# Weight preparation before the recurrence: splitting work among ScalarE, VectorE and GpSimd, and staging the first expert weight loads

A Trainium2 kernel in raw Bass, reviewed for correctness before it was run.

## The reference

~~~python
import numpy as np
import jax
import jax.numpy as jnp
def _softmax(x, axis=-1):
    return jax.nn.softmax(x, axis=axis)
def _gelu(x):
    return jax.nn.gelu(x, approximate=True)
def _silu(x):
    return jax.nn.silu(x)
def _sigmoid(x):
    return jax.nn.sigmoid(x)
def _layernorm(x, axis=-1, eps=1e-05):
    m = jnp.mean(x, axis=axis, keepdims=True)
    v = jnp.var(x, axis=axis, keepdims=True)
    return (x - m) / jnp.sqrt(v + eps)
def _scatter_add(tgt, idx, src, axis=0):
    return tgt.at[idx].add(src)
def _segment_sum(src, seg, n):
    return jax.ops.segment_sum(src, seg, n)
kernel_name = 'mk_adaln_ffn_d1_seqx_r4_936328'
def setup_inputs(seed: int=0):
    np.random.seed(seed)
    _w = jnp.asarray
    def _rec_inputs():
        import jax
        import jax.numpy as jnp
        _rk = jax.random.key(seed)
        x = -1.394e-06 + 0.9999 * jax.random.normal(jax.random.fold_in(_rk, 1), (16, 256, 512), jnp.float32)
        _lenS = 256 - jax.random.randint(jax.random.fold_in(_rk, 7), (16,), 0, max(1, 256 // 4) + 1, jnp.int32)
        _lenS2 = 256 - jax.random.randint(jax.random.fold_in(_rk, 8), (16,), 0, max(1, 256 // 4) + 1, jnp.int32)
        cond_2048 = -0.00499425 + 1.0058 * jax.random.normal(jax.random.fold_in(_rk, 11), (16, 512), jnp.float32)
        return (x, cond_2048)
    x, cond_2048 = _rec_inputs()
    def _L0_cond_setup():
        import jax, jax.numpy as jnp
        import numpy as np
        B, T, D = (16, 128, 512)
        key = jax.random.key(seed)
        k0, k1, k2, k3 = jax.random.split(key, 4)
        scale = 1.0 / np.sqrt(D)
        return {'initial_state': jax.random.normal(k0, (B, D), jnp.float32), 'inputs': jax.random.normal(k1, (B, T, D), jnp.float32), 'W_ih': jax.random.normal(k2, (D, 3 * D), jnp.float32) * scale, 'W_hh': jax.random.normal(k3, (D, 3 * D), jnp.float32) * scale, 'b_ih': jnp.zeros((3 * D,), jnp.float32), 'b_hh': jnp.zeros((3 * D,), jnp.float32)}
    _L0_cond_all = _L0_cond_setup()
    _L0_cond_in = {k: v for k, v in _L0_cond_all.items() if k in ('W_ih', 'W_hh', 'b_ih', 'b_hh')}
    del _L0_cond_all
    def _L0_ffn_setup():
        import jax, jax.numpy as jnp
        import numpy as np
        TOP_K = 2
        key = jax.random.key(seed)
        ks = jax.random.split(key, 5)
        B, T, D, E, H = (4, 512, 512, 8, 352)
        s = 1.0 / np.sqrt(D)
        sh = 1.0 / np.sqrt(H)
        return {'x': jax.random.normal(ks[0], (B, T, D), dtype=jnp.float32), 'Wg': jax.random.normal(ks[1], (E, D), dtype=jnp.float32) * s, 'W1': jax.random.normal(ks[2], (E, H, D), dtype=jnp.float32) * s, 'W2': jax.random.normal(ks[3], (E, H, D), dtype=jnp.float32) * s, 'W3': jax.random.normal(ks[4], (E, D, H), dtype=jnp.float32) * sh}
    _L0_ffn_all = _L0_ffn_setup()
    _L0_ffn_in = {k: v for k, v in _L0_ffn_all.items() if k in ('Wg', 'W1', 'W2', 'W3')}
    del _L0_ffn_all
    return {'x': x, 'cond_2048': cond_2048, 'L0_cond_W_ih': _L0_cond_in['W_ih'], 'L0_cond_W_hh': _L0_cond_in['W_hh'], 'L0_cond_b_ih': _L0_cond_in['b_ih'], 'L0_cond_b_hh': _L0_cond_in['b_hh'], 'L0_ffn_Wg': _L0_ffn_in['Wg'], 'L0_ffn_W1': _L0_ffn_in['W1'], 'L0_ffn_W2': _L0_ffn_in['W2'], 'L0_ffn_W3': _L0_ffn_in['W3']}
def reference(x, cond_2048, L0_cond_W_ih, L0_cond_W_hh, L0_cond_b_ih, L0_cond_b_hh, L0_ffn_Wg, L0_ffn_W1, L0_ffn_W2, L0_ffn_W3):
    import jax
    import jax.numpy as jnp
    def _L0_cond_ref(initial_state, inputs, W_ih, W_hh, b_ih, b_hh):
        import jax, jax.numpy as jnp
        import numpy as np
        B, T, D = (16, 128, 512)
        def cell(h, x):
            gi = x @ W_ih + b_ih
            gh = h @ W_hh + b_hh
            i_r, i_z, i_n = jnp.split(gi, 3, axis=-1)
            h_r, h_z, h_n = jnp.split(gh, 3, axis=-1)
            r = jax.nn.sigmoid(i_r + h_r)
            z = jax.nn.sigmoid(i_z + h_z)
            n = jnp.tanh(i_n + r * h_n)
            h_new = (1.0 - z) * n + z * h
            return (h_new, h_new)
        xs = jnp.swapaxes(inputs, 0, 1)
        _, hs = jax.lax.scan(cell, initial_state, xs)
        return jnp.swapaxes(hs, 0, 1)
    def _L0_ffn_ref(x, Wg, W1, W2, W3):
        import jax, jax.numpy as jnp
        import numpy as np
        TOP_K = 2
        E = Wg.shape[0]
        scores = jnp.einsum('btd,ed->bte', x, Wg)
        topk_s, topk_i = jax.lax.top_k(scores, TOP_K)
        probs = jax.nn.softmax(topk_s, axis=-1)
        onehot = (topk_i[..., None] == jnp.arange(E)).astype(x.dtype)
        w = jnp.einsum('btk,btke->bte', probs, onehot)
        y = jnp.zeros_like(x)
        for e in range(E):
            h = jax.nn.silu(jnp.einsum('btd,hd->bth', x, W1[e])) * jnp.einsum('btd,hd->bth', x, W2[e])
            y = y + w[..., e:e + 1] * jnp.einsum('bth,dh->btd', h, W3[e])
        return y
    x = x + _L0_ffn_ref(_L0_cond_ref(cond_2048, x, L0_cond_W_ih, L0_cond_W_hh, L0_cond_b_ih, L0_cond_b_hh), L0_ffn_Wg, L0_ffn_W1, L0_ffn_W2, L0_ffn_W3)
    return x
_drawn_inputs = setup_inputs
def setup_inputs(seed=0):
    import zlib
    import numpy as np
    out = dict(_drawn_inputs(seed))
    spreads = {'L0_cond_b_ih': (0.0, 0.1), 'L0_cond_b_hh': (0.0, 0.323)}
    factors = {'cond_2048': 3.616}
    for name, (base, spread) in spreads.items():
        noise = np.random.default_rng([zlib.crc32(name.encode()), seed]).standard_normal(out[name].shape)
        drawn = base * np.exp(spread * noise) if base else spread * noise
        out[name] = jnp.asarray(drawn.astype(out[name].dtype))
    for name, factor in factors.items():
        out[name] = (out[name] * factor).astype(out[name].dtype)
    return out
~~~

## The kernel before

This version passed the check below.

Parts that the change does not touch are left out, as marked.

~~~python
import itertools
from collections import namedtuple
from contextlib import ExitStack
import concourse.bass as bass
from concourse import mybir
F32 = mybir.dt.float32
F32R = mybir.dt.float32r
F16 = mybir.dt.float16
I32 = mybir.dt.int32
U32 = mybir.dt.uint32
ALU = mybir.AluOpType
ACT = mybir.ActivationFunctionType
AX_X = mybir.AxisListType.X
RMAX = bass.bass_isa.ReduceOp.max
P = 128
def gru_moe_kernel(nc, x_feat, x_tok, h0_feat, w_hh, b_feat, w_gate, w_units, w_inproj, out):
    CHUNKS, _, K, CHUNK_TOK = x_feat.shape
    B = h0_feat.shape[2]
    D = K * P
    M = 3 * K
    E = w_gate.shape[2]
    UNITS = w_units.shape[0]
    HE = UNITS * P // E
    WI = w_inproj.shape[0]
    MW = M // WI
    NTOK = CHUNKS * CHUNK_TOK
    T = NTOK // B
    BS = 4
    BTOK = BS * B
    UNITS_X = NTOK // P
    GS = P // B
    GROUPS = NTOK // P
    CAP = NTOK
    SLOTS = CAP // P
    DUMMY = E * SLOTS
    TILES = (2 * NTOK + E * (P - 1)) // P
    FULL = -((E * (P - 1) - 2 * NTOK) // P)
    NOBODY = 1 << 20
    HB = 3
    PARTS = ((0, 0), (0, 1), (1, 0))
    assert GS == 8 and E == 8 and HE == 352 and TILES == 71 and FULL == 57
    FIRST = 52
    CYCLE = 4
    MAIN_TILES = (T - FIRST) // CYCLE
    MAG_AT = ((-1, -1, 0), (1, 2, 6), (7, 8, 12), (13, 14, 18), (19, 20, 24), (25, 26, 30), (31, 32, 32),
              (41, 40, 39))
    HIGH_AT = tuple((6 * e + 3, 6 * e + 4, 6 * e + 5) for e in range(6)) + ((36, 37, 38), (44, 46, 48))
    ORDER = ((0, 1, 2),) * 6 + ((0, 2, 1), (1, 0, 2))
    LOW_AT = tuple(tuple((6 * e + 4 + 2 * i, 6 * e + 5 + 2 * i) for i in range(3)) for e in range(5))
    LOW_AT += (((34, 34), (35, 35), (36, 36)), ((37, 37), (38, 38), (39, 39)), ((45, 45), (47, 47), (49, 49)))
    RAW_SLOT = (7, 5, 6, 7, 5, 6, 7, 7)
    RAW_AFTER = {3: 0, 4: 1, 5: 2, 6: 3}
    LAST_RAW_AT = (39, 38, 20)
    def lows(e, w):
        return 6 * e + 2 * (ORDER[e].index(w) + 1)
    OUT_ROWS = (64,) * 28 + (96,) * 24
    assert sum(OUT_ROWS) == NTOK and len(OUT_ROWS) == FIRST
    def base(j):
        return FIRST + CYCLE * j
    def stage(j):
        return (j + 7) // 2 if j < FULL else GROUPS
    BLOCKS = T // BS
    EARLY = 12
    HALF, GATE = M // 2, M // 3
    Batch = namedtuple("Batch", "block wide first last bank at")
    Taken = namedtuple("Taken", "block first last batch half at")
    WIDE = 7
    BATCHES = [Batch(0, 0, 0, HALF, 0, -1), Batch(0, 0, HALF, M, 1, -1)]
# ... lines 69 to 80 left out
    MADE = [sum(b.block <= i for b in BATCHES) for i in range(BLOCKS)]
    TAKEN = []
# ... lines 83 to 99 left out
    LATE_X = GS * (WIDE - 1)
# ... lines 101 to 124 left out
    LAST = GROUPS - 1
# ... lines 126 to 141 left out
    ROUTED_BEFORE_A, BATCH_BEFORE_B, B_BEFORE_BATCH = {}, {}, {}
    routed, odd_batch, tile_b, tile_a = 0, 1, 0, 0
    A_BEFORE_R = {}
# ... lines 145 to 158 left out
    GRU = "R HN R_HN N_PRE Z N_H Z_NH H_HI H_NEW H_LO".split()
    FFN = "GATE HID MAG EXP UP_SCALE DOWN_SCALE HID_LO".split()
    ROUTE = "SCORE TOP INDEX INDEX_F HOT_0 HOT_1 PAIRS GAP RANK COUNT PICK POS POS_I BASE".split()
# ... lines 162 to 170 left out
    WCOLS = UP3 + 2 * HB * D
    SLOT = WCOLS // 2
    RAW2, RAW3 = K * HE, 2 * K * HE
    with ExitStack() as ctx:
        def sb(name, shape, dt=F32):
            return ctx.enter_context(nc.sbuf_tensor(name, shape, dt))
        def ps(name, shape, dt=F32):
            return ctx.enter_context(nc.psum_tensor(name, shape, dt))
        def sem(name):
            return ctx.enter_context(nc.semaphore(name))
# ... lines 181 to 208 left out
        spare = wexp[:].rearrange("p e n -> p (e n)").bitcast(F32)
        def place(slot, lo, hi):
            return spare[:, slot * SLOT + lo:slot * SLOT + hi]
        whh_raw = spare[:, 0:K * M * P].rearrange("p (k m) -> p k m", k=K)
        square = place(4, 0, 2 * P).rearrange("p (a b) -> p a b", a=2)
        filler = place(4, 2 * P, 2 * P + 2 * (DUMMY + 1))
        WORK = 4 * D
# ... lines 216 to 218 left out
            cols[0] += n
            return work[:, cols[0] - n:cols[0]]
        ysc_0 = part(D)
        sig = part(HE)
        hid = part(HE)
        hidT = part(HB * P).bitcast(F16).rearrange("p (c t) -> p c t", t=P)
        mag_junk = sig.bitcast(F16)[:, 0:HE]
        hid16 = sb("hid16", [P, 2, HB * P], F16)
        prep_junk = xgt[:, 0:MW * K * P]
        late = wih[:].rearrange("p a b n -> p (a b n)")
        def late_slot(i):
            return late[:, 2 * D * i:2 * D * (i + 1)]
        xg = (xgt[:, 0:2 * D],) + tuple(late_slot(i) for i in range(4))
        xT = tuple(v.rearrange("p (c t) -> p c t", t=P) for v in (xgt[:, 2 * D:4 * D],
                                                                 *(late_slot(i) for i in range(4, 7))))
        ysc = (ysc_0,) + tuple(late_slot(i).bitcast(F32) for i in (7, 8))
        hidTs = (hidT,) + tuple(late_slot(i)[:, 0:2 * HB * P].rearrange("p (c t) -> p c t", t=P)
                                for i in (9, 10))
        hid16s = (hid16, late_slot(11)[:, 0:2 * HB * P].rearrange("p (i n) -> p i n", i=2))
        def x_slot(j):
            return 0 if j < MAIN_TILES else 1 + (j - MAIN_TILES) % 3
        def g_slot(j):
            return 0 if j < MAIN_TILES else 1 + (j - MAIN_TILES) % 4
        def t_slot(j):
            return 0 if j < MAIN_TILES else 1 + (j - MAIN_TILES) % 2
        def h_slot(j):
            return 0 if j < MAIN_TILES else (j - MAIN_TILES) % 2
        def y_slot(j):
            return 0 if j < MAIN_TILES else (j + 1 - MAIN_TILES) % 3
        asum = sb("asum", [P, 2])
        hexp = sb("hexp", [P, 1])
        hscale = sb("hscale", [P, 1])
        yscale = sb("yscale", [P, 2])
        xrow = sb("xrow", [P, 2 * D], F16)
        score = sb("score", [P, E])
        top = sb("top", [P, 8])
        top_i = sb("top_i", [P, 8], U32)
        top_f = sb("top_f", [P, 2])
        hot = sb("hot", [P, 2, E])
# ... lines 258 to 266 left out
        RING = 12
# ... lines 268 to 300 left out
        h_tok = nc.dram_tensor("h_tok", [NTOK, 2 * D], F16, kind="Internal").ap()
        meta = nc.dram_tensor("meta", [(DUMMY + 1) * P, 2], F32, kind="Internal").ap()
# ... lines 303 to 312 left out
        BATCH_BANKS = (gi_ps, b_ps, gi2_ps)
        GI_BATCHES = len(BATCHES)
        def route_ps(g):
            return a_ps if g < LAST else gi_ps
        small_loaded = sem("small_loaded")
        whh_loaded = [sem(f"whh_loaded_{k}") for k in range(K)]
        x_loaded = sem("x_loaded")
        wi_loaded = [sem(f"wi_loaded_{p}") for p in range(WI)]
        raw_loaded = [[sem(f"raw_loaded_{e}_{w}") for w in range(3)] for e in range(E)]
        filled = sem("filled")
        meta_filled = sem("meta_filled")
        out_ready = sem("out_ready")
        consts = sem("consts")
        setup = sem("setup")
        whh_mag = sem("whh_mag")
        whh_scaled = sem("whh_scaled")
        whh_hi = sem("whh_hi")
        wi_mag = sem("wi_mag")
        h_measured = sem("h_measured")
        h_turned = sem("h_turned")
        h_topped = sem("h_topped")
        h_spread = sem("h_spread")
        wi_measured = sem("wi_measured")
        wi_turned = sem("wi_turned")
        wi_topped = sem("wi_topped")
        wi_spread = sem("wi_spread")
        wi_scaled = sem("wi_scaled")
        wi_hi = sem("wi_hi")
        wi_lo = sem("wi_lo")
# ... lines 342 to 395 left out
        SC_W, SC_H, SC_G, SC_PW, SC_PH, SC_PG, SC_IH, SC_INV, SC_GAP = range(9)
        SC_SEED, SC_MINUS = 10, 11
        bhn = bias[:, 1, 2 * K:M].unsqueeze(2).to_broadcast([P, K, B])
        def scale(i):
            return sc[:, i:i + 1]
        def inverse(j, i):
# ... lines 402 to 412 left out
        def weights(e, w, i):
            at, size = ((UP1, UP2 // 2), (UP2, UP2 // 2), (UP3, HB * D))[w]
            return wexp[:, bass.ds(e, 1), at + i * size:at + (i + 1) * size]
        def wi_raw(p):
            n = MW * K * P
            return spare[:, 2 * SLOT + p * n:2 * SLOT + (p + 1) * n]
        RAW_DMAS = [[16 * n for n in (u, u, HB)] for u in
                    (((e + 1) * HE - 1) // P - e * HE // P + 1 for e in range(E))]
        TURNED = y_ps[0:3, 0:P]
        SPREAD = y_ps[:, P:P + 3]
        X_TURNED = gi_ps[0:1, HALF * BTOK:HALF * BTOK + P]
        X_SPREAD = gi_ps[:, 0:1]
        ACT_HIGHS = 2
        N_CONSTS, N_SETUP = 15, 58
        block = ctx.enter_context(nc.Block())
        @block.sync
        def _(sp):
# ... lines 430 to 434 left out
            def load_unit(e, w, i):
                got = raw_loaded[e][w]
                if w < 2:
# ... lines 438 to 440 left out
                    sp.dma_start(up[:, :, lo - e * HE:hi - e * HE],
                                 w_units[u][:, w * K * P:(w + 1) * K * P].rearrange("p (c h) -> p c h", h=P)
                                 [:, :, lo - u * P:hi - u * P]).then_inc(got, 16)
                    return
                rows = w_units.rearrange("u p n -> (u p) n")[:, 2 * K * P:3 * K * P]
                n = min(P, HE - i * P)
                sp.dma_start(raw_in(e, 2)[0:n, i * D:(i + 1) * D],
                             rows[e * HE + i * P:e * HE + i * P + n]).then_inc(got, 16)
            def load_units(e, w, lo=0, hi=None):
                units = range(RAW_DMAS[e][w] // 16)
                for i in units[lo:hi]:
                    load_unit(e, w, i)
            def load_raw(t):
                for e, before in RAW_AFTER.items():
                    for i, w in enumerate(ORDER[before]):
                        if t == LOW_AT[before][i][1] + 1:
                            sp.wait_ge(prep_lo, lows(before, w))
                            load_units(e, w, 0, 2)
                        elif t == LOW_AT[before][i][1] + 2:
                            load_units(e, w, 2)
                if t == LAST_RAW_AT[2]:
                    load_units(E - 1, 2)
                elif t == LAST_RAW_AT[1]:
                    sp.wait_ge(prep_lo, lows(E - 2, 0))
                    load_units(E - 1, 1)
                elif t == LAST_RAW_AT[0]:
                    sp.wait_ge(prep_lo, lows(E - 2, 2))
# ... lines 468 to 516 left out
            sp.dma_start(bias[:], b_feat).then_inc(small_loaded, 16)
            sp.dma_start(wg_raw[:], w_gate).then_inc(small_loaded, 16)
            for k in range(K):
                sp.dma_start(whh_raw[:, k], w_hh[:, k]).then_inc(whh_loaded[k], 16)
            for p in range(WI):
                sp.dma_start(wi_raw(p), w_inproj[p]).then_inc(wi_loaded[p], 16)
            sp.wait_ge(wi_loaded[WI - 1], 16)
            load_x(1)
            sp.wait_ge(consts, 2)
            for e in range(3):
                for w in range(3):
                    load_units(e, w)
            sp.wait_ge(filled, 1)
            sp.dma_start(meta.rearrange("(p n) c -> p (n c)", p=P), filler[:]).then_inc(meta_filled, 16)
            for t in range(T):
                if t < FIRST:
                    sp.wait_ge(gh_ready, 3 * t + 1)
                if t % GS == (4 if t < LATE_X else 2) and t // GS + 2 < UNITS_X:
                    load_x(t // GS + 2)
                load_raw(t)
                if t % GS == 1 and t >= GS:
# ... lines 538 to 565 left out
            take_up(MAIN_TILES + 5)
            take_up(MAIN_TILES + 6)
            for j in range(MAIN_TILES + 4, TILES):
                turn_gathered(j)
                if j + 3 < TILES:
                    take_up(j + 3)
        @block.gpsimd
        def _(pool):
            G = nc.gpsimd
            n_list = [0]
            def chain(ins):
                n_list[0] += 1
                ins.then_inc(list_ops, 1)
                pool.wait_ge(list_ops, n_list[0])
            def gather(j):
                pool.wait_ge(mt_loaded[j % RING], 16 * (j // RING + 1))
                there = min(stage(j), LAST) + 1
                pool.wait_ge(h_stored, 16 * there)
                if j - 4 >= MAIN_TILES:
                    pool.wait_ge(gathered_turned[j % 4], 16 * (j // 4))
                elif j >= MAIN_TILES:
                    pool.wait_ge(gi_mm, GI_BATCHES)
                elif j:
                    pool.wait_ge(gathered_turned[(j - 1) % 4], 16 * ((j - 1) // 4 + 1))
                else:
                    pool.wait_ge(prep_mag, 3 * E)
                pool.indirect_dma_start(
                    out=xg[g_slot(j)], out_offset=None, in_=h_tok[0:there * P],
                    in_offset=bass.IndirectOffsetOnAxis(ap=mt[:, j % RING, 0:1].bitcast(I32), axis=0),
                    bounds_check=there * P - 1, oob_is_err=False).then_inc(x_gathered[j % 4], 16)
            def add_rows(j):
                pool.wait_ge(y_taken, j + 1)
                if j:
                    pool.wait_ge(y_added, 16 * j)
                else:
                    pool.wait_ge(out_ready, 16 * len(OUT_ROWS))
                pool.indirect_dma_start(
                    out=out, out_offset=bass.IndirectOffsetOnAxis(ap=mt[:, j % RING, 0:1].bitcast(I32), axis=0),
                    in_=ysc[y_slot(j)], in_offset=None, compute_op=ALU.add,
                    bounds_check=NTOK - 1, oob_is_err=False).then_inc(y_added, 16)
            def append(g, i):
                pool.wait_ge(route_ops, route(g, "POS_I"))
                pool.wait_ge(probs, 2 * (g + 1))
                if g == 0:
                    pool.wait_ge(meta_filled, 16)
                pool.indirect_dma_start(
                    out=meta, out_offset=bass.IndirectOffsetOnAxis(ap=pos_i[:, i:i + 1], axis=0),
                    in_=meta_sb[:, g, i], in_offset=None,
                    bounds_check=DUMMY * P - 1, oob_is_err=False).then_inc(meta_stored, 16)
            def grow(g):
                grown = scan[:, 0, E + 1:2 * E + 1]
                if g < GROUPS:
                    pool.wait_ge(route_ops, route(g, "COUNT"))
                    chain(G.tensor_tensor(fill[:], fill[:], count[:], ALU.add))
                    chain(G.tensor_scalar(grown, fill[:], float(P), None, ALU.is_ge))
# ... lines 621 to 648 left out
            chain(G.iota(filler[:].rearrange("p (n c) -> p n c", c=2)[:, :, 0:1].bitcast(I32),
                         pattern=[[0, DUMMY + 1], [0, 1]], base=NOBODY, channel_multiplier=0))
            pool.sem_inc(filled, 1)
            for raw in [raw_in(e, 2) for e in (0, 1, 2, 7)]:
                chain(G.memset(raw[HE - (HB - 1) * P:P, (HB - 1) * D:HB * D], 0.0))
            chain(G.memset(scan[:], 0.0))
            chain(G.memset(fill[:], 0.0))
            chain(G.memset(tiles[:], 0.0))
            chain(G.memset(taken[:], float(DUMMY)))
            chain(G.iota(meta_sb[:, :, :, 0:1].rearrange("p g i c -> p g (i c)").bitcast(I32),
                         pattern=[[P, GROUPS], [0, 2]], base=0, channel_multiplier=1))
            pool.sem_inc(consts, 1)
            for t in range(T):
                if t == T - 4:
                    pool.wait_ge(gh_ready, behind_n(t))
                    gather(MAIN_TILES)
                    gather(MAIN_TILES + 1)
                for j in range(MAIN_TILES):
                    if t == base(j) - 3:
                        pool.wait_ge(gh_ready, behind_n(t))
                        gather(j)
                    elif t == base(j) + 8:
                        pool.wait_ge(gh_ready, behind_n(t))
                        add_rows(j)
                g, s = divmod(t - GS, GS)
                if g >= 0 and s == 5 - (g == LAST - 1):
                    pool.wait_ge(gh_ready, behind_n(t))
                    append(g, 0)
                    if g == LAST - 1:
                        append(g, 1)
                    grow(g)
                elif 1 <= g and s == 1:
                    pool.wait_ge(gh_ready, behind_n(t))
                    append(g - 1, 1)
            gather(MAIN_TILES + 2)
# ... lines 684 to 696 left out
            for j in range(TILES - 5, TILES):
                add_rows(j)
            pool.wait_ge(y_added, 16 * TILES)
        @block.scalar
        def _(act):
            S = nc.scalar
            def x_magnitude(u):
# ... lines 704 to 708 left out
                S.activation(xrow[:, 0:K * P], x_raw[:].rearrange("p k t -> p (k t)"), ACT.Abs,
                             accum_out=x_sum[:]).then_inc(x_mag, 1)
            def x_high(u):
                act.wait_ge(x_scaled, u + 1)
                act.wait_ge(gi_mm, MADE[2 * u - 1])
                S.activation(xs[:, 0], x_raw[:], ACT.Copy, scale=x_sc[:]).then_inc(x_hi, 1)
            def wi_magnitude(p):
                act.wait_ge(wi_loaded[p], 16)
                if p:
                    act.wait_ge(wi_mag, p)
                else:
                    act.wait_ge(whh_mag, K)
                S.activation(prep_junk, wi_raw(p), ACT.Abs, accum_out=wi_sum[:, p:p + 1]).then_inc(wi_mag, 1)
            def wi_high(p):
                act.wait_ge(wi_scaled, 1)
                S.activation(wih[:, p, 0], wi_raw(p), ACT.Copy, scale=wi_sc[:]).then_inc(wi_hi, 1)
            n_mag = [0]
            def measure(e, w):
                act.wait_ge(raw_loaded[e][w], RAW_DMAS[e][w])
                if e:
                    act.wait_ge(prep_measured, e + 1)
                if n_mag[0]:
                    act.wait_ge(prep_mag, n_mag[0])
                else:
                    act.wait_ge(wi_mag, WI)
                raw = raw_in(e, w)
                S.activation(xgt[:, 0:raw.shape[1]], raw, ACT.Abs, accum_out=prep_sum[:, w:w + 1]
                             ).then_inc(prep_mag, 1)
                n_mag[0] += 1
            def prep(t):
                for e in range(E):
                    for w in range(3):
                        if t == MAG_AT[e][w]:
                            measure(e, w)
                    if t in HIGH_AT[e]:
                        i = HIGH_AT[e].index(t)
                        w = ORDER[e][i]
                        act.wait_ge(prep_scale, e + 1)
                        if i == 0:
                            if e == 0:
                                act.wait_ge(setup, N_SETUP)
                            elif e == 2:
                                act.wait_ge(wi_lo, WI)
                            elif e == 4:
                                act.wait_ge(meta_filled, 16)
                        if e in (5, 6):
                            act.wait_ge(prep_lo, lows(e - 1, w))
                        elif e == 7:
                            act.wait_ge(prep_lo, 6 * e + 2 * i)
                        S.activation(split_out(e, w, 0), raw_in(e, w), ACT.Copy,
                                     scale=prep_sc[:, e % 2, w:w + 1]).then_inc(prep_hi, 1)
            def seed(gh, values, seeded):
                S.activation(gh[:], values.unsqueeze(2).to_broadcast([P, K, 2, B]), ACT.Copy,
                             scale=scale(SC_SEED)).then_inc(seeded, 1)
            def gi_of(t, gate):
                i, at = t // BS, t % BS * B
# ... lines 765 to 767 left out
            def gru_acts(t):
                act.wait_ge(gru_ops, gru(t, "R"))
                S.activation(rs[:], rpre[:], ACT.Sigmoid, scale=scale(SC_INV)).then_inc(sig_r, 1)
                if t + 1 < T:
                    seed(gr_ps, gi_of(t + 1, 0), r_seeded)
# ... lines 773 to 777 left out
                act.wait_ge(gru_ops, gru(t, "Z"))
                S.activation(zs[:], zpre[:], ACT.Sigmoid, scale=scale(SC_MINUS)).then_inc(sig_z, 1)
                if t + 1 < T:
                    seed(gz_ps, gi_of(t + 1, 1), z_seeded)
            def gate_sigmoid(j):
                act.wait_ge(a_mm, j + 1)
                act.wait_ge(tsc_loaded[j % 8], 16 * (j // 8 + 1))
                if j:
                    act.wait_ge(hid_mag, j)
                S.activation(sig[:], a_ps[:, 0:HE], ACT.Sigmoid, scale=inverse(j, 0)).then_inc(sig_a, 1)
            def magnitude(j):
                act.wait_ge(ffn_ops, ffn(j, "HID"))
# ... lines 790 to 820 left out
            def probabilities(g):
                act.wait_ge(route_ops, route(g, "GAP"))
                for i in range(2):
                    S.activation(meta_sb[:, g, i, 1:2], gap[:], ACT.Sigmoid,
                                 scale=sc[:, SC_GAP + i:SC_GAP + i + 1]).then_inc(probs, 1)
            act.wait_ge(setup, 1)
            S.activation(opening[:], iota_e[:, 0:1], ACT.Sigmoid)
            x_magnitude(0)
            for k in range(K):
                act.wait_ge(whh_loaded[k], 16)
                if k:
                    act.wait_ge(whh_mag, k)
                S.activation(prep_junk, whh_raw[:, k], ACT.Abs, accum_out=mags[:, k:k + 1]).then_inc(whh_mag, 1)
            wi_magnitude(0)
            act.wait_ge(whh_scaled, 1)
            for k in range(ACT_HIGHS):
                S.activation(whh[:, 0, k], whh_raw[:, k], ACT.Copy, scale=scale(SC_W)).then_inc(whh_hi, 1)
                wi_magnitude(k + 1)
            for p in range(ACT_HIGHS + 1, WI):
                wi_magnitude(p)
            for p in range(1, WI - 1):
                wi_high(p)
            measure(0, 0)
            wi_high(WI - 1)
            x_magnitude(1)
            measure(0, 1)
            act.wait_ge(setup, N_SETUP)
            act.wait_ge(gates_open, 1)
            seed(gr_ps, gi_of(0, 0), r_seeded)
            seed(gn_ps, bhn, n_seeded)
            seed(gz_ps, gi_of(0, 1), z_seeded)
            for t in range(T):
                gru_acts(t)
# ... lines 854 to 887 left out
        def _(dve):
            V = nc.vector
            n_setup = [0]
            def chain(ins):
                n_setup[0] += 1
                ins.then_inc(setup, 1)
                dve.wait_ge(setup, n_setup[0])
            def exponents(bits, exp, sums):
                chain(V.tensor_scalar(bits, sums.bitcast(I32), 0x7F800000, None, ALU.bitwise_and))
                return V.tensor_scalar(exp, bits, 2.0 ** -23, 87.0, ALU.mult, ALU.max)
# ... lines 898 to 904 left out
            def x_measure(u):
                dve.wait_ge(x_mag, u + 1)
                if u:
                    dve.wait_ge(x_turned, u)
                exponents(x_bits[:], x_exp[:], x_sum[:]).then_inc(x_measured, 1)
            def x_largest(u):
                dve.wait_ge(x_turned, u + 1)
# ... lines 912 to 921 left out
            def x_low(u):
                dve.wait_ge(x_hi, u + 1)
                V.scalar_tensor_tensor(out=xs[:, 1], in0=x_raw[:], scalar=x_sc[:], in1=xs[:, 0],
                                       op0=ALU.mult, op1=ALU.subtract).then_inc(x_lo, 1)
            def wi_scale():
                dve.wait_ge(wi_mag, WI)
                chain(V.tensor_reduce(wi_most[:], wi_sum[:], AX_X, ALU.max))
                exponents(prep_bits[:, 0:1], prep_exp[:, 0:1], wi_most[:]).then_inc(wi_measured, 1)
                dve.wait_ge(wi_turned, 1)
                largest(prep_top, prep_diag, TURNED[0:1], 1).then_inc(wi_topped, 1)
                dve.wait_ge(wi_spread, 1)
                scales(wi_pw[:], wi_sc[:], SPREAD[:, 0:1])
                dve.sem_inc(wi_scaled, 1)
            def wi_low(p):
                if p:
                    dve.wait_ge(wi_hi, p)
                V.scalar_tensor_tensor(out=wih[:, p, 1], in0=wi_raw(p), scalar=wi_sc[:], in1=wih[:, p, 0],
                                       op0=ALU.mult, op1=ALU.subtract).then_inc(wi_lo, 1)
            def take_batch(n):
                i, first, last, batch, half, _ = TAKEN[n]
                width = BTOK * (1 + BATCHES[batch].wide)
                made = BATCH_BANKS[BATCHES[batch].bank][:, 0:(last - first) * width]
                dve.wait_ge(gi_mm, batch + 1)
                V.scalar_tensor_tensor(
                    out=gi[:, i % 3, first:last],
                    in0=made.rearrange("p (m t) -> p m t", t=width)[:, :, half * BTOK:(half + 1) * BTOK],
                    scalar=gi_inv[:, i // 2 % 2:i // 2 % 2 + 1],
                    in1=gi_bias[:, first:last].unsqueeze(2).to_broadcast([P, last - first, BTOK]),
                    op0=ALU.mult, op1=ALU.add).then_inc(gi_taken, 1)
            def low_halves(t):
                for e in range(E):
# ... lines 953 to 956 left out
            def low(e, i, w, part):
# ... lines 958 to 960 left out
                V.scalar_tensor_tensor(out=split_out(e, w, 1)[:, at], in0=raw_in(e, w)[:, at],
                                       scalar=prep_sc[:, e % 2, w:w + 1], in1=split_out(e, w, 0)[:, at],
                                       op0=ALU.mult, op1=ALU.subtract).then_inc(prep_lo, 1)
            def gru_step(t):
                now, new = t % 2, (t + 1) % 2
# ... lines 966 to 1003 left out
            def expert_measure(e):
                dve.wait_ge(prep_mag, 3 * (e + 1))
                exponents(prep_bits[:], prep_exp[:], prep_sum[:]).then_inc(prep_measured, 1)
            def expert_largest(e):
                dve.wait_ge(prep_turned, e + 2)
# ... lines 1009 to 1048 left out
            def behind_z(t):
# ... lines 1050 to 1053 left out
                if g >= 0 and t < BS * EARLY:
                    if s == 3:
                        number(g)
                    elif s == 4:
                        pair(g)
            def route_op(g, name, ins, wait=True):
                ins.then_inc(route_ops, 1)
                if wait:
# ... lines 1062 to 1152 left out
            x_scale(0)
            exponents(prep_bits[:, 0:2], prep_exp[:, 0:2], mags[:, 5:7]).then_inc(h_measured, 1)
            V.tensor_scalar(xs[:, 0], x_raw[:], x_sc[:], None, ALU.mult).then_inc(x_hi, 1)
            dve.wait_ge(h_turned, 1)
            largest(prep_top, prep_diag, TURNED[0:2], 2).then_inc(h_topped, 1)
            x_low(0)
            dve.wait_ge(h_spread, 1)
            scales(sc[:, SC_PH:SC_PG + 1], sc[:, SC_H:SC_G + 1], SPREAD[:, 0:2])
            chain(V.tensor_scalar(scale(SC_IH), scale(SC_PH), 2.0 ** -14, None, ALU.mult))
            chain(V.tensor_scalar(h_now[:, 0], h_now[:, 1], scale(SC_H), None, ALU.mult))
            first = h_parts(2 * GS - 1)
            chain(V.tensor_copy(first[:, :, 0], h_now[:, 0]))
            chain(V.tensor_tensor(first[:, :, 1], h_now[:, 0], first[:, :, 0], ALU.subtract))
            chain(V.tensor_scalar(scale(SC_GAP), scale(SC_PG), 2.0 ** -14, scale(SC_IH), ALU.mult, ALU.mult))
            chain(V.tensor_scalar(scale(SC_GAP + 1), scale(SC_GAP), -1.0, None, ALU.mult))
            chain(V.tensor_scalar(wg_scaled[:], wg_raw[:], scale(SC_G), None, ALU.mult))
            chain(V.tensor_copy(wg[:, :, :, 0], wg_scaled[:]))
            chain(V.tensor_tensor(wg[:, :, :, 1], wg_scaled[:], wg[:, :, :, 0], ALU.subtract))
            dve.wait_ge(whh_mag, K)
            chain(V.tensor_reduce(mags[:, 4:5], mags[:, 0:4], AX_X, ALU.add))
            exponents(prep_bits[:, 0:1], prep_exp[:, 0:1], mags[:, 4:5]).then_inc(prep_measured, 1)
            dve.wait_ge(prep_turned, 1)
            largest(prep_top, prep_diag, TURNED[0:1], 1).then_inc(prep_topped, 1)
            dve.wait_ge(prep_spread, 1)
            scales(scale(SC_PW), scale(SC_W), SPREAD[:, 0:1])
            dve.sem_inc(whh_scaled, 1)
            for k in range(ACT_HIGHS, K):
                chain(V.tensor_scalar(whh[:, 0, k], whh_raw[:, k], scale(SC_W), None, ALU.mult))
            for k in (*range(ACT_HIGHS, K), *range(ACT_HIGHS)):
                if k < ACT_HIGHS:
                    dve.wait_ge(whh_hi, k + 1)
                chain(V.scalar_tensor_tensor(out=whh[:, 1, k], in0=whh_raw[:, k], scalar=scale(SC_W),
                                             in1=whh[:, 0, k], op0=ALU.mult, op1=ALU.subtract))
            chain(V.tensor_scalar(scale(SC_INV), scale(SC_PW), 2.0 ** -14, scale(SC_IH), ALU.mult, ALU.mult))
            wi_scale()
            chain(V.tensor_scalar(wih[:, 0, 0], wi_raw(0), wi_sc[:], None, ALU.mult))
            for p in range(WI):
                wi_low(p)
            chain(V.tensor_scalar(gi_inv[:, 0:1], wi_pw[:], 2.0 ** -28, x_pw[:], ALU.mult, ALU.mult))
            chain(V.tensor_scalar(scale(SC_SEED), scale(SC_W), 0.5, scale(SC_H), ALU.mult, ALU.mult))
            chain(V.tensor_scalar(scale(SC_MINUS), scale(SC_INV), -1.0, None, ALU.mult))
            assert n_setup[0] == N_SETUP, n_setup
            take_batch(0)
            take_batch(1)
            for t in range(T):
                gru_step(t)
# ... lines 1199 to 1238 left out
        def _(pe):
# ... lines 1240 to 1264 left out
            def project(n):
# ... lines 1266 to 1271 left out
                    pe.wait_ge(ffn_ops, ffn(B_BEFORE_BATCH[n] - 1, "HID"))
                if n == 0:
                    pe.wait_ge(x_scaled, 1)
                elif n > 1 and not bank and (i + 1) // 2 < UNITS_X:
                    pe.wait_ge(x_scaled, (i + 1) // 2 + 1)
                at = i % 2 * BTOK
                for m in range(first, last):
                    p, b = divmod(m, MW)
                    if n < 2 and b == 0:
                        pe.wait_ge(wi_lo, p + 1)
                    for c, (x_part, w_part) in enumerate(PARTS):
                        for k in range(K):
                            mm = pe.matmul(BATCH_BANKS[bank][:, (m - first) * width:(m - first + 1) * width],
                                           wih[:, p, w_part, (b * K + k) * P:(b * K + k + 1) * P],
                                           xs[:, x_part, k, at:at + width],
                                           start=(c == 0 and k == 0), stop=(c == 2 and k == K - 1))
                mm.then_inc(gi_mm, 1)
            experts = {}
            def expert_of(j):
# ... lines 1291 to 1314 left out
            DOWN = [(i, b) for i in range(3) for b in range(HB)]
# ... lines 1316 to 1359 left out
            def turn_exponents(e):
                pe.wait_ge(prep_measured, e + 2)
                if e > 0:
                    pe.wait_ge(prep_scale, e)
                pe.matmul(TURNED, prep_exp[:], ident[:], start=True, stop=True).then_inc(prep_turned, 1)
            def spread_exponents(e):
                pe.wait_ge(prep_topped, e + 2)
                pe.matmul(SPREAD, ones[0:3, :], prep_diag[0:3, :], start=True, stop=True).then_inc(prep_spread, 1)
            def turn_x_exponent(u):
                pe.wait_ge(x_measured, u + 1)
                if u:
                    pe.wait_ge(gi_taken, bank_taken(sum(b.at < x_turned_at(u) for b in BATCHES), 0))
                pe.matmul(X_TURNED, x_exp[:], ident[:], start=True, stop=True).then_inc(x_turned, 1)
            def spread_x_exponent(u):
                pe.wait_ge(x_topped, u + 1)
                pe.matmul(X_SPREAD, ones[0:1, :], x_diag[0:1, :], start=True, stop=True).then_inc(x_spread, 1)
            def run(work):
                kind, n = work[0], work[1]
# ... lines 1378 to 1409 left out
            pe.wait_ge(h_measured, 1)
            pe.matmul(TURNED[0:2], prep_exp[:, 0:2], ident[:], start=True, stop=True).then_inc(h_turned, 1)
            pe.wait_ge(h_topped, 1)
            pe.matmul(SPREAD[:, 0:2], ones[0:2, :], prep_diag[0:2, 0:2], start=True, stop=True).then_inc(h_spread, 1)
            pe.wait_ge(prep_measured, 1)
            pe.matmul(TURNED[0:1], prep_exp[:, 0:1], ident[:], start=True, stop=True).then_inc(prep_turned, 1)
            pe.wait_ge(prep_topped, 1)
            pe.matmul(SPREAD[:, 0:1], ones[0:1, :], prep_diag[0:1, 0:1], start=True, stop=True).then_inc(prep_spread, 1)
            pe.wait_ge(wi_measured, 1)
            pe.matmul(TURNED[0:1], prep_exp[:, 0:1], ident[:], start=True, stop=True).then_inc(wi_turned, 1)
            pe.wait_ge(wi_topped, 1)
            pe.matmul(SPREAD[:, 0:1], ones[0:1, :], prep_diag[0:1, 0:1], start=True, stop=True).then_inc(wi_spread, 1)
            for _ in range(10):
                pe.matmul(b_ps[:], ident[:], whh[:, 0, 0, 0:512], start=True, stop=True)
            for n in range(2):
                project(n)
            pe.wait_ge(setup, N_SETUP)
            for t in range(T):
                recur(t)
                for work in blocks(t):
                    run(work)
            for work in tail:
                run(work)
def kernel(x, cond_2048, L0_cond_W_ih, L0_cond_W_hh, L0_cond_b_ih, L0_cond_b_hh,
           L0_ffn_Wg, L0_ffn_W1, L0_ffn_W2, L0_ffn_W3):
    import numpy as np
    import concourse.bacc as bacc
# ... lines 1437 to 1439 left out
    B, T, D = x.shape
    K, M = D // P, 3 * D // P
    E, H, _ = np.asarray(L0_ffn_W1).shape
    STEPS, WI = 32, 4
    CHUNKS, TOK = T // STEPS, STEPS * B
# ... lines 1445 to 1469 left out
    args = [nc.dram_tensor(f"in_{n}", a.shape, mb.dt.from_np(a.dtype), kind="ExternalInput").ap()
            for n, a in arrays.items()]
    y = nc.dram_tensor("out_y", (T * B, D), mb.dt.float32, kind="ExternalOutput").ap()
# ... lines 1473 to 1476 left out
~~~

## The change

The change shortens the set-up before the GRU recurrence by giving idle GpSimd two of the low-half weight computations, `whh[:, 1, 0]` and `wih[:, WI - 1, 1]`. GpSimd forms each as a scaled fp32 copy in a borrowed stretch of expert slot 6, followed by a subtract of the fp16 high half. VectorE also takes half of the last `whh` magnitude sum from ScalarE, and the high half of the last `wih` piece is made first so that GpSimd can start early. The loads of expert 1's third matrix and all of expert 2 move into the first six recurrence steps, which frees slot 6 and thins the DMA traffic during set-up.

~~~diff
--- before.py
+++ after.py
@@ -49,8 +49,10 @@
     LOW_AT = tuple(tuple((6 * e + 4 + 2 * i, 6 * e + 5 + 2 * i) for i in range(3)) for e in range(5))
     LOW_AT += (((34, 34), (35, 35), (36, 36)), ((37, 37), (38, 38), (39, 39)), ((45, 45), (47, 47), (49, 49)))
     RAW_SLOT = (7, 5, 6, 7, 5, 6, 7, 7)
     RAW_AFTER = {3: 0, 4: 1, 5: 2, 6: 3}
+    FIRST_RAW = {0: ((1, 2, 0, None),), 1: ((2, 0, 0, 2),), 2: ((2, 0, 2, None),), 3: ((2, 1, 0, 2),),
+                 4: ((2, 1, 2, None),), 5: ((2, 2, 0, None),)}
     LAST_RAW_AT = (39, 38, 20)
     def lows(e, w):
         return 6 * e + 2 * (ORDER[e].index(w) + 1)
     OUT_ROWS = (64,) * 28 + (96,) * 24
@@ -224,8 +226,9 @@
         hidT = part(HB * P).bitcast(F16).rearrange("p (c t) -> p c t", t=P)
         mag_junk = sig.bitcast(F16)[:, 0:HE]
         hid16 = sb("hid16", [P, 2, HB * P], F16)
         prep_junk = xgt[:, 0:MW * K * P]
+        prep_scaled = place(6, 0, MW * K * P)
         late = wih[:].rearrange("p a b n -> p (a b n)")
         def late_slot(i):
             return late[:, 2 * D * i:2 * D * (i + 1)]
         xg = (xgt[:, 0:2 * D],) + tuple(late_slot(i) for i in range(4))
@@ -244,8 +247,9 @@
         def h_slot(j):
             return 0 if j < MAIN_TILES else (j - MAIN_TILES) % 2
         def y_slot(j):
             return 0 if j < MAIN_TILES else (j + 1 - MAIN_TILES) % 3
+        scaled = prep_scaled
         asum = sb("asum", [P, 2])
         hexp = sb("hexp", [P, 1])
         hscale = sb("hscale", [P, 1])
         yscale = sb("yscale", [P, 2])
@@ -322,8 +326,10 @@
         filled = sem("filled")
         meta_filled = sem("meta_filled")
         out_ready = sem("out_ready")
         consts = sem("consts")
+        pool_scaled = sem("pool_scaled")
+        pool_low = sem("pool_low")
         setup = sem("setup")
         whh_mag = sem("whh_mag")
         whh_scaled = sem("whh_scaled")
         whh_hi = sem("whh_hi")
@@ -450,8 +456,12 @@
                 units = range(RAW_DMAS[e][w] // 16)
                 for i in units[lo:hi]:
                     load_unit(e, w, i)
             def load_raw(t):
+                if t == 1:
+                    sp.wait_ge(pool_low, 2)
+                for e, w, lo, hi in FIRST_RAW.get(t, ()):
+                    load_units(e, w, lo, hi)
                 for e, before in RAW_AFTER.items():
                     for i, w in enumerate(ORDER[before]):
                         if t == LOW_AT[before][i][1] + 1:
                             sp.wait_ge(prep_lo, lows(before, w))
@@ -522,11 +532,10 @@
                 sp.dma_start(wi_raw(p), w_inproj[p]).then_inc(wi_loaded[p], 16)
             sp.wait_ge(wi_loaded[WI - 1], 16)
             load_x(1)
             sp.wait_ge(consts, 2)
-            for e in range(3):
-                for w in range(3):
-                    load_units(e, w)
+            for e, w in ((0, 0), (0, 1), (0, 2), (1, 0), (1, 1)):
+                load_units(e, w)
             sp.wait_ge(filled, 1)
             sp.dma_start(meta.rearrange("(p n) c -> p (n c)", p=P), filler[:]).then_inc(meta_filled, 16)
             for t in range(T):
                 if t < FIRST:
@@ -571,13 +580,18 @@
                     take_up(j + 3)
         @block.gpsimd
         def _(pool):
             G = nc.gpsimd
-            n_list = [0]
+            n_list, n_scaled = [0], [0]
             def chain(ins):
                 n_list[0] += 1
                 ins.then_inc(list_ops, 1)
                 pool.wait_ge(list_ops, n_list[0])
+            def spare_low(out, raw, high, s):
+                G.tensor_scalar(scaled[:, 0:raw.shape[1]], raw, s, None, ALU.mult).then_inc(pool_scaled, 1)
+                n_scaled[0] += 1
+                pool.wait_ge(pool_scaled, n_scaled[0])
+                return G.tensor_tensor(out, scaled[:, 0:raw.shape[1]], high, ALU.subtract)
             def gather(j):
                 pool.wait_ge(mt_loaded[j % RING], 16 * (j // RING + 1))
                 there = min(stage(j), LAST) + 1
                 pool.wait_ge(h_stored, 16 * there)
@@ -657,8 +671,14 @@
             chain(G.memset(taken[:], float(DUMMY)))
             chain(G.iota(meta_sb[:, :, :, 0:1].rearrange("p g i c -> p g (i c)").bitcast(I32),
                          pattern=[[P, GROUPS], [0, 2]], base=0, channel_multiplier=1))
             pool.sem_inc(consts, 1)
+            pool.wait_ge(whh_hi, 1)
+            spare_low(whh[:, 1, 0], whh_raw[:, 0], whh[:, 0, 0], scale(SC_W)).then_inc(pool_low, 1)
+            pool.wait_ge(wi_scaled, 1)
+            pool.wait_ge(wi_hi, 1)
+            pool.wait_ge(pool_low, 1)
+            spare_low(wih[:, WI - 1, 1], wi_raw(WI - 1), wih[:, WI - 1, 0], wi_sc[:]).then_inc(pool_low, 1)
             for t in range(T):
                 if t == T - 4:
                     pool.wait_ge(gh_ready, behind_n(t))
                     gather(MAIN_TILES)
@@ -747,9 +767,10 @@
                         if i == 0:
                             if e == 0:
                                 act.wait_ge(setup, N_SETUP)
                             elif e == 2:
-                                act.wait_ge(wi_lo, WI)
+                                act.wait_ge(wi_lo, WI - 1)
+                                act.wait_ge(pool_low, 2)
                             elif e == 4:
                                 act.wait_ge(meta_filled, 16)
                         if e in (5, 6):
                             act.wait_ge(prep_lo, lows(e - 1, w))
@@ -829,20 +850,21 @@
             for k in range(K):
                 act.wait_ge(whh_loaded[k], 16)
                 if k:
                     act.wait_ge(whh_mag, k)
-                S.activation(prep_junk, whh_raw[:, k], ACT.Abs, accum_out=mags[:, k:k + 1]).then_inc(whh_mag, 1)
+                half = M * P if k < K - 1 else M * P // 2
+                S.activation(prep_junk[:, 0:half], whh_raw[:, k, 0:half], ACT.Abs, accum_out=mags[:, k:k + 1]
+                             ).then_inc(whh_mag, 1)
             wi_magnitude(0)
             act.wait_ge(whh_scaled, 1)
             for k in range(ACT_HIGHS):
                 S.activation(whh[:, 0, k], whh_raw[:, k], ACT.Copy, scale=scale(SC_W)).then_inc(whh_hi, 1)
                 wi_magnitude(k + 1)
             for p in range(ACT_HIGHS + 1, WI):
                 wi_magnitude(p)
-            for p in range(1, WI - 1):
+            for p in (WI - 1, *range(1, WI - 1)):
                 wi_high(p)
             measure(0, 0)
-            wi_high(WI - 1)
             x_magnitude(1)
             measure(0, 1)
             act.wait_ge(setup, N_SETUP)
             act.wait_ge(gates_open, 1)
@@ -933,9 +955,9 @@
                 scales(wi_pw[:], wi_sc[:], SPREAD[:, 0:1])
                 dve.sem_inc(wi_scaled, 1)
             def wi_low(p):
                 if p:
-                    dve.wait_ge(wi_hi, p)
+                    dve.wait_ge(wi_hi, p + 1)
                 V.scalar_tensor_tensor(out=wih[:, p, 1], in0=wi_raw(p), scalar=wi_sc[:], in1=wih[:, p, 0],
                                        op0=ALU.mult, op1=ALU.subtract).then_inc(wi_lo, 1)
             def take_batch(n):
                 i, first, last, batch, half, _ = TAKEN[n]
@@ -1167,27 +1189,30 @@
             chain(V.tensor_scalar(scale(SC_GAP + 1), scale(SC_GAP), -1.0, None, ALU.mult))
             chain(V.tensor_scalar(wg_scaled[:], wg_raw[:], scale(SC_G), None, ALU.mult))
             chain(V.tensor_copy(wg[:, :, :, 0], wg_scaled[:]))
             chain(V.tensor_tensor(wg[:, :, :, 1], wg_scaled[:], wg[:, :, :, 0], ALU.subtract))
+            dve.wait_ge(whh_loaded[K - 1], 16)
+            chain(V.tensor_reduce(mags[:, 4:5], whh_raw[:, K - 1, M * P // 2:M * P], AX_X, ALU.add,
+                                  apply_absolute_value=True))
             dve.wait_ge(whh_mag, K)
-            chain(V.tensor_reduce(mags[:, 4:5], mags[:, 0:4], AX_X, ALU.add))
-            exponents(prep_bits[:, 0:1], prep_exp[:, 0:1], mags[:, 4:5]).then_inc(prep_measured, 1)
+            chain(V.tensor_reduce(mags[:, 7:8], mags[:, 0:5], AX_X, ALU.add))
+            exponents(prep_bits[:, 0:1], prep_exp[:, 0:1], mags[:, 7:8]).then_inc(prep_measured, 1)
             dve.wait_ge(prep_turned, 1)
             largest(prep_top, prep_diag, TURNED[0:1], 1).then_inc(prep_topped, 1)
             dve.wait_ge(prep_spread, 1)
             scales(scale(SC_PW), scale(SC_W), SPREAD[:, 0:1])
             dve.sem_inc(whh_scaled, 1)
             for k in range(ACT_HIGHS, K):
                 chain(V.tensor_scalar(whh[:, 0, k], whh_raw[:, k], scale(SC_W), None, ALU.mult))
-            for k in (*range(ACT_HIGHS, K), *range(ACT_HIGHS)):
+            for k in (*range(ACT_HIGHS, K), *range(1, ACT_HIGHS)):
                 if k < ACT_HIGHS:
                     dve.wait_ge(whh_hi, k + 1)
                 chain(V.scalar_tensor_tensor(out=whh[:, 1, k], in0=whh_raw[:, k], scalar=scale(SC_W),
                                              in1=whh[:, 0, k], op0=ALU.mult, op1=ALU.subtract))
             chain(V.tensor_scalar(scale(SC_INV), scale(SC_PW), 2.0 ** -14, scale(SC_IH), ALU.mult, ALU.mult))
             wi_scale()
             chain(V.tensor_scalar(wih[:, 0, 0], wi_raw(0), wi_sc[:], None, ALU.mult))
-            for p in range(WI):
+            for p in range(WI - 1):
                 wi_low(p)
             chain(V.tensor_scalar(gi_inv[:, 0:1], wi_pw[:], 2.0 ** -28, x_pw[:], ALU.mult, ALU.mult))
             chain(V.tensor_scalar(scale(SC_SEED), scale(SC_W), 0.5, scale(SC_H), ALU.mult, ALU.mult))
             chain(V.tensor_scalar(scale(SC_MINUS), scale(SC_INV), -1.0, None, ALU.mult))
@@ -1277,9 +1302,12 @@
                 at = i % 2 * BTOK
                 for m in range(first, last):
                     p, b = divmod(m, MW)
                     if n < 2 and b == 0:
-                        pe.wait_ge(wi_lo, p + 1)
+                        if p < WI - 1:
+                            pe.wait_ge(wi_lo, p + 1)
+                        else:
+                            pe.wait_ge(pool_low, 2)
                     for c, (x_part, w_part) in enumerate(PARTS):
                         for k in range(K):
                             mm = pe.matmul(BATCH_BANKS[bank][:, (m - first) * width:(m - first + 1) * width],
                                            wih[:, p, w_part, (b * K + k) * P:(b * K + k + 1) * P],
@@ -1423,8 +1451,9 @@
                 pe.matmul(b_ps[:], ident[:], whh[:, 0, 0, 0:512], start=True, stop=True)
             for n in range(2):
                 project(n)
             pe.wait_ge(setup, N_SETUP)
+            pe.wait_ge(pool_low, 1)
             for t in range(T):
                 recur(t)
                 for work in blocks(t):
                     run(work)
~~~

## The check

The check is the build for the chip, then a run in the instruction-level simulator with its race detector on. The run must end, and the outputs must be finite and agree with the reference within bounds. The ways it can end:

A. it passes
B. a data race: two accesses to the same memory (SBUF, PSUM or DRAM) that nothing orders, a PSUM bank conflict among them
C. a semaphore race: a wait that different increments can meet, or an increment or clear that is not ordered with a wait and can change what the wait sees
D. deadlock or hang: instructions wait on each other for ever, whether the build finds the cycle, the simulator stops, or the run times out
E. NaN or inf turns up in an output or on the way
F. wrong values: finite, but they differ from the reference by more than the check allows
G. a read of memory that was never written or still holds another tile's data, or an access out of bounds
H. the build refuses the kernel: no space, an operand or instruction that the hardware rules do not allow, or a check of the builder such as low-precision accumulation
I. the chip stops the program with an error

## The review, before the run

**Slot 6 scratch.** `prep_scaled = place(6, 0, MW * K * P)` covers words 0 to 1535 of slot 6, which is also expert 2's raw slot.
- Expert 2 is no longer loaded before the loop. Its first DMA comes at t=1, after `sp.wait_ge(pool_low, 2)`.
- The second `pool_low` increment sits on the last `tensor_tensor` that reads the scratch.
- GpSimd's zero fill for `raw_in(2, 2)` lies near words 3840 to 4351, so the scratch does not touch it.
- The second `spare_low` overwrites the scratch only after `pool.wait_ge(pool_low, 1)`.
- Between the scale and the subtract there is `pool.wait_ge(pool_scaled, n_scaled[0])`. The Trainium skill's "GPSIMD Engine Reference" asks for such a wait when one Pool instruction might read another core's output.

**Inputs of the GpSimd work.** `whh_hi >= 1` means ScalarE wrote `whh[:, 0, 0]`. That write followed `whh_scaled` and `whh_loaded[0]`, so `SC_W` and the raw data are ordered transitively. `wi_hi >= 1` now means p=3, because the loop is `(WI - 1, *range(1, WI - 1))`. `wi_raw(3)` was awaited by ScalarE in `wi_magnitude(3)`.

**wi_hi and wi_lo counts.** The `wi_hi` increments are 1 for p=3, 2 for p=1 and 3 for p=2. `wi_low(1)` waits for 2 and `wi_low(2)` for 3. `wi_lo` ends at 3. PE waits for at most `p + 1 = 3`, and ScalarE for `WI - 1 = 3`. No visible wait still asks for 4.

**PE readers.** `project(0)` covers m 0 to 5, so p is 0 and 1. `project(1)` covers p=2 with `wi_lo` 3 and p=3 with `pool_low` 2. That last wait also covers the high half of p=3 through `wi_hi`. `whh[:, 1, 0]` is guarded by `pe.wait_ge(pool_low, 1)` before `recur(0)`. The warm-up matmuls read `whh[:, 0, 0]`. VectorE still waits for `whh_hi` 2 at k=1 before `wi_scale`, so they stay ordered.

**Overwriting the raw weights.** Expert 0's split writes slot 0 at t=3 and no longer finds all `whh` lows inside `setup`. It still follows gru steps, which follow PE's `recur(0)`, which follows `pool_low`. Expert 2 writes slot 2 after `wi_lo` 3 and `pool_low` 2. Expert 3 writes slot 3, which holds `wi_raw(3)`, later on the same ScalarE queue.

**Setup count.** One chained reduce is added and one chained low is removed, so the total stays at `N_SETUP = 58` and the assertion holds.

**Deferred loads.**
- (1,2) is issued at t=0 and measured at t=6.
- (2,0) has 4 units, cut 0:2 and 2:None, issued at t=1 and 2 and measured at t=7.
- (2,1) is issued at t=3 and 4 and measured at t=8.
- (2,2) is issued at t=5 and measured at t=12.

SP's first `prep_lo` wait in `load_raw` is at t=6, behind all of these. `load_x(2)` at t=4 depends on unit 1's split, which block 2 needs before step 8, so no cycle forms. GpSimd signals `filled` and `consts` before its new waits, so nothing upstream blocks on it.

**Magnitudes.** ScalarE sums words 0 to 767 of k=3 and VectorE sums 768 to 1535 after `whh_loaded[K - 1]`. They write columns 3 and 4, and the reduce over `mags[:, 0:5]` follows `whh_mag` K. The total is the same apart from rounding.

**Numerics.** The weight scales are derived from exponents, so they should be powers of two and the product exact. The two-step subtract then gives what the fused form gave.

**Least trust.** `mags[:, 7:8]` is a new column, and the declaration of `mags` is neither shown nor changed. Columns up to 6 were in use, so a width of 8 is likely but unproven. The other builder-dependent points are `apply_absolute_value=True`, the per-partition scalar on GpSimd, and the subtract with fp32 and fp16 inputs and an fp16 output. Two more semaphores should fit.

Chances: A 84%, B 4%, C 1%, D 2%, E 1%, F 2%, G 1%, H 5%, I 0%.

Forecast: A.

## The result

The version passed the check. It also gave the right result on a Trainium2 chip.

## An earlier try

An earlier version of this change failed with a data race:

~~~text
RaceCondition: Single-core race (core 0)
WRITE(wexp) without proper synchronization with prior op WRITE(wexp) which is Pool instruction #22, but this WRITE is only synchronized with Pool instructions through #21. The current op is SDMA packets on HWDGE queue of SP (qSPDynamicHW) engines 0,1,2,3,4,5,6,7,8,9,10,11,12,13,14,15 (#13 on engine 0).
Prior Instruction I-3200 :  PL TensorScalarPtr wait:S[whh_hi]>=1 out=[dt.float32@wexp_set+30464:[[34816, 128], [1, 1536]]] in=[dt.float32@wexp_set:[[34816, 128], [1, 1536]], dt.float32@sc_set:[[12, 128], [1, 1]]] op0=AluOpType.mult reverse0=False op1=AluOpType.bypass reverse1=False apply_transpose=False is_tensor_scalar_addr=False is_scalar_tensor_tensor=False is_tensor_tensor_scan=False negate_second_output=False  update:S[pool_scaled]++1
Current Instruction I-68 :  SP DMACopy wait:S[consts]>=2 out=[dt.float32@wexp_set+30464:[[34816, 128], [352, 4], [1, 128]]] in=[dt.float32@in_w_units_set:[[1536, 128], [128, 4], [1, 128]]] queue=qSPDynamicHW mode=Copy oob_is_err=True cce_op=AluOpType.bypass single_packet=False ant_dge_precooked=True  update:S[raw_loaded_0_0]+=16
~~~

From that version to this one:

~~~diff
--- before.py
+++ after.py
@@ -221,19 +221,19 @@
             cols[0] += n
             return work[:, cols[0] - n:cols[0]]
         ysc_0 = part(D)
         sig = part(HE)
         hid = part(HE)
         hidT = part(HB * P).bitcast(F16).rearrange("p (c t) -> p c t", t=P)
         mag_junk = sig.bitcast(F16)[:, 0:HE]
         hid16 = sb("hid16", [P, 2, HB * P], F16)
         prep_junk = xgt[:, 0:MW * K * P]
-        prep_scaled = place(7, 0, MW * K * P)
+        prep_scaled = place(6, 0, MW * K * P)
         late = wih[:].rearrange("p a b n -> p (a b n)")
         def late_slot(i):
             return late[:, 2 * D * i:2 * D * (i + 1)]
         xg = (xgt[:, 0:2 * D],) + tuple(late_slot(i) for i in range(4))
         xT = tuple(v.rearrange("p (c t) -> p c t", t=P) for v in (xgt[:, 2 * D:4 * D],
                                                                  *(late_slot(i) for i in range(4, 7))))
         ysc = (ysc_0,) + tuple(late_slot(i).bitcast(F32) for i in (7, 8))
         hidTs = (hidT,) + tuple(late_slot(i)[:, 0:2 * HB * P].rearrange("p (c t) -> p c t", t=P)
                                 for i in (9, 10))
@@ -451,18 +451,20 @@
                 rows = w_units.rearrange("u p n -> (u p) n")[:, 2 * K * P:3 * K * P]
                 n = min(P, HE - i * P)
                 sp.dma_start(raw_in(e, 2)[0:n, i * D:(i + 1) * D],
                              rows[e * HE + i * P:e * HE + i * P + n]).then_inc(got, 16)
             def load_units(e, w, lo=0, hi=None):
                 units = range(RAW_DMAS[e][w] // 16)
                 for i in units[lo:hi]:
                     load_unit(e, w, i)
             def load_raw(t):
+                if t == 1:
+                    sp.wait_ge(pool_low, 2)
                 for e, w, lo, hi in FIRST_RAW.get(t, ()):
                     load_units(e, w, lo, hi)
                 for e, before in RAW_AFTER.items():
                     for i, w in enumerate(ORDER[before]):
                         if t == LOW_AT[before][i][1] + 1:
                             sp.wait_ge(prep_lo, lows(before, w))
                             load_units(e, w, 0, 2)
                         elif t == LOW_AT[before][i][1] + 2:
                             load_units(e, w, 2)
~~~

## Which parts matter

Each of these was run through the same check:

- the change without its part at lines 575 to 661 (from `n_list = [0]`) of the kernel before: deadlocked ("DeadlockException: Deadlock detected! / simulate(): machine quiescent with 49 timeline(s) still parked — deadlock: /   core 0 I-19169: parked on DeviceAcquire { device: Engine { engine: PE, component: WAIT_STAGE }, role: OTHER, parts: DeviceParts { mask: 65535, mode: 0 } }")
- the change without its part at lines 751 to 844 (from `act.wait_ge(wi_lo, WI)`) of the kernel before: failed with a data race ("RaceCondition: Single-core race (core 0) / READ(wih) without proper synchronization with prior op WRITE(wih) which is Activation instruction #16, but this READ is only synchronized with Activation instructions through #13. / Prior Instruction I-5757 : ACT Activation wait:S[wi_scaled]>=1 out=[dt.float16@wih_set+9216:[[12288, 128], [1, 1536]]] in=[dt.float32@wexp_set+13312:[[34816, 128], [1, 1536]], 0, dt.float32@wi_sc_set:[[1, 128], [1, 1]], 0] func=ActivationFunctionType.Copy  update:S[wi_hi]++1")
- the change without its part at lines 937 to 1181 (from `dve.wait_ge(wi_hi, p)`) of the kernel before: failed with a data race ("RaceCondition: Single-core race (core 0) / WRITE(whh) without proper synchronization with prior op WRITE(whh) which is DVE instruction #55, but this WRITE is only synchronized with DVE instructions through #50. / Prior Instruction I-9936 : DVE TensorScalarPtr wait:S[whh_hi]>=1 out=[dt.float16@whh_set+6144:[[12288, 128], [1, 1536]]] in=[dt.float32@wexp_set:[[34816, 128], [1, 1536]], dt.float32@sc_set:[[12, 128], [1, 1]], dt.float16@whh_set:[[12288, 128], [1, 1536]]] op0=AluOpType.mult reverse0=False op1=AluOpType.subtract reverse1=False apply_transpose=Fa")

## Why

**The scratch.** `prep_scaled = place(6, 0, MW * K * P)` holds GpSimd's scaled weights in the first 1536 words of slot 6. The earlier try used slot 7, where `RAW_SLOT` puts expert 0. SP fills that slot straight after `sp.wait_ge(consts, 2)`, and Pool raises `consts` before it touches the scratch. The tool reported exactly that pair: Pool's write at `wexp_set+30464`, which is 7 × 4352, against the `raw_loaded_0_0` DMA.

Slot 6 has no load before the loop. Its first one, expert 2's first matrix, is issued in `load_raw(1)` behind `sp.wait_ge(pool_low, 2)`. The second `pool_low` increment is on the subtract that last reads the scratch. Between the two uses stands `pool.wait_ge(pool_low, 1)`.

Slot and wait changed together, so the runs do not tell which alone would do. At t=1 SP has also passed `sp.wait_ge(gh_ready, 3 * t + 1)`. If PE's recurrence raises that semaphore (the lines are left out), it already follows `pool_low`, and the SP wait may be redundant. Not run.

**Which piece `wi_hi` counts.** Pool reads `wih[:, WI - 1, 0]` after `pool.wait_ge(wi_hi, 1)`. This is right only because ScalarE now runs `(WI - 1, *range(1, WI - 1))`.

The run with ScalarE's part left out shows the slip. Counting its queue gives the opening sigmoid, `x_magnitude(0)`, four `whh` sums, the mixed magnitudes and highs up to #12, then piece 1 at #13, piece 2 at #14, `measure(0, 0)` at #15 and piece 3 at #16. The message names the write to `wih_set+9216`, which is 3 × 3072 and so the high half of piece 3. It calls that write #16 and says the reader is ordered only through #13.

The print omits the reader. It must be Pool: PE had also waited for `wi_lo` 3, and so for the third `wi_hi`. That run would later have met `act.wait_ge(wi_lo, WI)`, which asks for 4 where only 3 increments remain. Not run.

The same renumbering moves VectorE to `dve.wait_ge(wi_hi, p + 1)`. Keeping `p` would let `wi_low(1)` start after piece 3 alone. Not run by itself.

**One writer for each low half.** VectorE now loops over `*range(1, ACT_HIGHS)`, so Pool alone writes `whh[:, 1, 0]`. With VectorE's part left out, the tool found a second write to `whh` unordered with VectorE's write at offset 6144, which is `whh[:, 1, 0]`. Both writers compute the same quantity, but nothing orders them.

**Readers of Pool's results.** `project(0)` covers pieces 0 and 1. `project(1)` reaches piece 3 at m=9 and there runs `pe.wait_ge(pool_low, 2)`. `pe.wait_ge(pool_low, 1)` stands before `recur(0)`.

With Pool's part left out, Pool's stream goes from `pool.sem_inc(consts, 1)` straight to its loop, and nothing ever raises `pool_low`. PE meets its first such wait in `project(1)`, before any recurrence. The tool reported a deadlock with a PE instruction parked on the wait stage, which fits. It does not say which wait that instruction is. This is a missing increment rather than a cycle.

**Raw weights overwritten later.** `act.wait_ge(setup, N_SETUP)` no longer covers Pool's read of `whh_raw[:, 0]` in slot 0. That read is ordered through `pool_low`, PE's `recur(0)` and the gate steps before ScalarE writes slot 0 at t=3. For Pool's read of `wi_raw(WI - 1)`, which lies in slot 3, there is `act.wait_ge(pool_low, 2)`. Neither was left out alone.

**Numbers.** VectorE sums the second half of the last `whh` block into column 4, and the total of columns 0 to 4 goes to column 7. One chained reduce comes in and one chained low half goes out, so `N_SETUP` stays 58. The scaled product is exact if the scales are powers of two, as `exponents` suggests. The code of `scales` is left out. The pass shows only that the outputs stay within bounds.

## On a chip

The version gave the right result on a Trainium2 chip, so what the simulator's pass leaves open is mainly whether the set-up really gets shorter. The Trainium skill's "SBUF — State Buffer" says that a VectorE instruction with two SBUF inputs, or in a 2-port mode, shuts out a GpSimd instruction that reads SBUF, and the other way round; GpSimd's new work may run beside such VectorE instructions. No timing is shown.

## The review in hindsight

The forecast was right. Two steps decided it. The first was the scratch: "Its first DMA comes at t=1, after `sp.wait_ge(pool_low, 2)`", with the slot's owner named as expert 2. The earlier try failed at that place when the scratch lay in expert 0's slot.

The second was the renumbering: "`wi_hi >= 1` now means p=3", followed by recounting every `wi_hi` and `wi_lo` wait. The run without ScalarE's part failed on exactly that meaning.

The review also saw that `setup` no longer covers Pool's read of `whh_raw[:, 0]`, and found the longer path through `recur(0)`. Its least trusted place, column 7 of `mags`, was a fair doubt because the declaration is left out, and the build accepted it. It did not point out that VectorE has to give up k=0 because two engines would otherwise write `whh[:, 1, 0]` unordered. The third run reported such a race.

## What to carry to other kernels

When work moves to another engine through a borrowed buffer, find every other use of that buffer and check that each later fill waits for the borrower's last read; a start-up semaphore raised before the borrowing, such as `consts` in the earlier try, does not cover it. When the order of operations behind a counting semaphore changes, recompute which operation each count stands for and revisit every waiter. Take the moved work away from its old engine as well: two unordered writes of the same values are still a race. Check that the increments of every new semaphore reach the highest count that any waiter asks for, or that waiter parks for ever.
